# A change to a kernel

A Trainium2 kernel in raw Bass. Each change is traced through the code before it is run; then its result is given, and at the end why.

## The inputs

From the reference program:

~~~python
kernel_name = 'mk_gnn_resnorm_d2_gnn_r8_77a32c'
~~~

The reference program's inputs, by name, type and shape:

~~~text
x: float32 [6250, 128]
src: int32 [200000]
dst: int32 [200000]
edge_attr_128: float32 [200000, 128]
L0_gnn_msg_W1: float32 [384, 128]
L0_gnn_msg_b1: float32 [128]
L0_gnn_msg_W2: float32 [128, 128]
L0_gnn_msg_b2: float32 [128]
L0_gnn_upd_W1: float32 [256, 128]
L0_gnn_upd_b1: float32 [128]
L0_gnn_upd_W2: float32 [128, 128]
L0_gnn_upd_b2: float32 [128]
L0_gnn_ln_gamma: float32 [128]
L0_gnn_ln_beta: float32 [128]
L1_gnn_W1: float32 [256, 128]
L1_gnn_b1: float32 [128]
L1_gnn_W2: float32 [128, 128]
L1_gnn_b2: float32 [128]
~~~

## The kernel

This version passes the check below. Parts that the changes do not touch are left out, as marked.

~~~python
import numpy as np
import concourse.bass as bass
from concourse import mybir
from contextlib import ExitStack
F32, BF16, F16, I32 = mybir.dt.float32, mybir.dt.bfloat16, mybir.dt.float16, mybir.dt.int32
ALU = mybir.AluOpType
ACT = mybir.ActivationFunctionType
AX = mybir.AxisListType
N_NODES, N_EDGES, D = 6250, 200000, 128
P = 128
QT, GQ = 4, 7
GT = QT * GQ
GE = GT * P
GROUPS = -(-N_EDGES // GE)
TILES = GROUPS * GT
QUADS = GROUPS * GQ
EP = TILES * P
NB = -(-N_NODES // P)
NP_ = NB * P
NW = NP_ + P
SPREAD = -(-(EP - N_EDGES) // (NP_ - N_NODES))
W0 = 20
WIN = [(0, W0), (2, 10), (5, 12), (8, 12)]
AB = 25
A2 = 2 * AB
ROFF = [A2 * sum(w for _, w in WIN[:j]) for j in range(QT)]
# ... lines 27 to 32 stand in the diff
CH = 7
CHUNKS = NB // CH
CN = CH * P
HN = CN // 2
SW = D + 1
SWP = 132
EPS = 1e-5
SKIP = 8192
def bass_gnn_two_layers(nc, x_nm, xT, eT, src_pt, dst_pt, src_row, dst_row, dst_first, dst_last,
# ... lines 42 to 45 left out
    P_d = dram("P_d", (NP_, D), F32)
    Q_d = dram("Q_d", (NW, 3 * D), BF16)
    rel_d = dram("rel_d", (EP,), BF16)
    A_d = dram("A_d", (GROUPS, P, NB * P), BF16)
    acc_d = dram("acc_d", (NW, SWP), F32)
    x1_d = dram("x1_d", (NP_, D), F32)
    deg_d = dram("deg_d", (NP_,), F32)
    rdeg_d = dram("rdeg_d", (NP_,), F32)
    with ExitStack() as top:
        def sem(name, ctx=top):
            return ctx.enter_context(nc.semaphore(name))
        def sb(name, shape, dt=F32, ctx=top):
            return ctx.enter_context(nc.sbuf_tensor(name, shape, dt))
        sumT = sb("sumT", [P, NW])
        deg = sb("deg", [P, NW])
        flag = sb("flag", [1, 1], I32)
        offs = sb("offs", [1, QUADS], I32)
        gbase = sb("gbase", [1, GROUPS], I32)
# ... lines 64 to 69 stand in the diff
        eps_col = sb("eps_col", [P, 1])
        u1a, wagg, bagg, u2 = sb("u1a", [P, D]), sb("wagg", [P, D]), sb("bagg", [1, D]), sb("u2", [P, D])
        ub1_sb, ub2bc, gbc, bbc = sb("ub1_sb", [P, 1]), sb("ub2bc", [P, D]), sb("gbc", [P, D]), sb("bbc", [P, D])
        with ExitStack() as both:
# ... lines 74 to 81 stand in the diff
            i_in = [sem(f"i_in{k}") for k in range(2)]
            names = locals()
            run_parts(nc, (build_prepare, build_edges), ("", ""), lambda n: sem(n, both), names)
        with ExitStack() as ctx:
            build_nodes(nc, ctx, lambda n: sem(n, ctx), lambda n, s, d=F32: sb(n, s, d, ctx), locals())
# ... lines 87 to 109 left out
        @block.vector
        def _(dve):
            for part in parts:
                part["vector"](dve)
def build_prepare(nc, ctx, sem, sb, v):
# ... lines 115 to 120 stand in the diff
    b1bc = sb("b1bc", [P, D])
    RP, RQ = 98, 4
    RC = RQ * QT * P
    R_i, RB_i, relR = sb("R_i", [RP, RC + 1], I32), sb("RB_i", [RP, RQ], I32), sb("relR", [RP, RC], BF16)
    falls = sb("falls", [RP, RC], BF16)
# ... lines 126 to 132 stand in the diff
    PR, QR = 4, 4
    Pst = [sb(f"Pst{i}", [P, CH, D]) for i in range(PR)]
    qf = [sb(f"qf{i}", [P, CH, D]) for i in range(2)]
    qr = [sb(f"qr{i}", [P, CH, D]) for i in range(2)]
    Qst = [sb(f"Qst{i}", [P, CH, 3, D], BF16) for i in range(QR)]
    zeros = sb("zeros", [P, 3 * D], BF16)
    ps_p, ps_q = ([ctx.enter_context(nc.psum_tensor(f"ps_{n}{i}", [P, 8, D], F32)) for i in range(2)] for n in "pq")
    w_in, b_in, t_in, r_in, s_in = sem("w_in"), sem("b_in"), sem("t_in"), sem("rows_in"), sem("s_in")
    u_in, wt, flag_ready, weights_ready = sem("u_in"), sem("wt"), sem("flag_ready"), sem("weights_ready")
    x_in = [sem(f"x_in{i}") for i in range(CHUNKS)]
    made, dv, p_mm, q_mm, p_out, q1_out, q2_out, r_out, q3_out, qf_out = (
        sem(n) for n in ("made", "dv", "p_mm", "q_mm", "p_out", "q1_out", "q2_out", "r_out", "q3_out", "qf_out"))
    rel_ready, bad_ready, bad_sum, st_z, st_r = (
        sem(n) for n in ("rel_ready", "bad_ready", "bad_sum", "st_z", "st_r"))
    st_p = [sem(f"st_p{i}") for i in range(PR)]
    st_q = [sem(f"st_q{i}") for i in range(QR)]
    def sync(sp):
        sp.dma_start(wab[:], v["mW1"][0:2 * D, :].rearrange("(c k) n -> k c n", c=2)).then_inc(w_in, 16)
        sp.dma_start(b1bc[:], v["mb1"].partition_broadcast(P)).then_inc(b_in, 16)
# ... lines 152 to 154 left out
        rows = v["dst_row"]
        sp.dma_start(R_i[:], bass.AP(rows.tensor, rows.offset, [[RC, RP], [1, RC + 1]])).then_inc(r_in, 16)
# ... lines 157 to 161 left out
        for to, a in ((v["ub2bc"], v["ub2"]), (v["gbc"], v["gamma"]), (v["bbc"], v["beta"])):
            sp.dma_start(to[:], a.partition_broadcast(P)).then_inc(u_in, 16)
        sp.wait_ge(made, 5)
        sp.dma_start(Q_d[NP_:NW, :], zeros[:]).then_inc(st_z, 16)
# ... lines 166 to 169 left out
        sp.wait_ge(rel_ready, 1)
        sp.dma_start(rel_d.rearrange("(r c) -> r c", c=RC), relR[:]).then_inc(st_r, 16)
        for c in range(CHUNKS):
            sp.wait_ge(q3_out, c + 1)
            sp.dma_start(Q_d[c * CN:(c + 1) * CN, :].rearrange("(p j) n -> p j n", j=CH),
# ... lines 175 to 181 stand in the diff
                sp.dma_start(v["first_i0"][:], v["dst_first"][0:GT].partition_broadcast(P)).then_inc(v["i_in"][0], 16)
    def gpsimd(pool):
        pool.iota(pid_i[:], [[0, 1]], base=0, channel_multiplier=1).then_inc(made, 1)
        pool.iota(iota[:], [[1, 1000]], base=0, channel_multiplier=0, allow_small_or_imprecise_dtypes=True).then_inc(made, 1)
# ... lines 186 to 191 stand in the diff
        pool.memset(v["deg"][0:1, :], 0.0).then_inc(made, 1)
        pool.wait_ge(made, 6)
        for m in (ident, identb):
            pool.affine_select(out=m[:], in_=m[:], compare_op=ALU.not_equal, fill=1.0, base=0,
                               pattern=[[-1, P]], channel_multiplier=1).then_inc(made, 1)
# ... lines 197 to 199 left out
        for c in range(GT):
            q, t = divmod(c, QT)
            pool.indirect_dma_start(v["gath"][:, q, t * D:(t + 1) * D], None, P_d,
                                    bass.IndirectOffsetOnAxis(ap=v["src_i"][0][:, c:c + 1], axis=0)).then_inc(v["g_in"][q], 16)
    def tensor(pe):
        pe.wait_ge(w_in, 16)
        def table(c, half):
            ps, done, free = ((ps_p, p_mm, p_out), (ps_q, q_mm, qf_out))[half]
# ... lines 208 to 210 left out
            for j in range(CH):
                nodes = xT_sb[:, c * CN:(c + 1) * CN].rearrange("k (p j) -> k j p", j=CH)[:, j, :]
                last = nc.tensor.matmul(ps[c % 2][:, j, :], nodes, wab[:, half, :], start=True, stop=True)
# ... lines 214 to 217 left out
        for half in range(2):
            for c in range(2, CHUNKS):
                table(c, half)
        pe.wait_ge(u_in, 160)
        pe.wait_ge(made, 8)
        nc.tensor.matmul(ps_p[1][:, 0, :], mw2[:], ident[:], is_transpose=True, start=True, stop=True).then_inc(wt, 1)
# ... lines 224 to 230 left out
    def scalar(act):
        firsts, lasts = v["dst_first"], v["dst_last"]
        with nc.allow_non_contiguous_dma(reason="one word for each quad"):
            act.dma_start(RB_i[:], firsts[0:TILES].rearrange("(r q t) -> r q t", q=RQ, t=QT)[:, :, 0]).then_inc(r_in, 16)
        act.dma_start(F_i[:], bass.AP(firsts.tensor, firsts.offset, [[GT, GROUPS], [1, GT + 1]])).then_inc(t_in, 16)
        act.dma_start(L_i[:], lasts.rearrange("(g t) -> g t", t=GT)).then_inc(t_in, 16)
        act.dma_start(F1_i[:], firsts[0:TILES].rearrange("(a t) -> a t", a=1)).then_inc(t_in, 16)
        act.dma_start(v["src_i"][0][:], v["src_pt"][:, 0:GT]).then_inc(s_in, 16)
        def copy_p(c):
# ... lines 240 to 242 left out
            nc.scalar.activation(Pst[c % PR][:], ps_p[c % 2][:, 0:CH, :], ACT.Copy).then_inc(p_out, 1)
        def first_part(c):
# ... lines 245 to 247 left out
            nc.scalar.activation(Qst[c % QR][:, :, 0, :], qf[c % 2][:], ACT.Copy).then_inc(q1_out, 1)
        def second_part(c):
            act.wait_ge(r_out, c + 1)
            nc.scalar.activation(Qst[c % QR][:, :, 1, :], qr[c % 2][:], ACT.Copy).then_inc(q2_out, 1)
# ... lines 252 to 264 left out
        nc.scalar.activation(mw2T[:], ps_p[1][:, 0, :], ACT.Copy).then_inc(wt, 1)
        act.wait_ge(wt, 3)
        nc.scalar.activation(v["wagg"][:], ps_p[1][:, 1, :], ACT.Copy)
        nc.scalar.activation(v["bagg"][:], ps_p[1][0:1, 2, :], ACT.Copy).then_inc(weights_ready, 1)
    def vector(dve):
        n = [0]
        def link(ins):
            n[0] += 1
            ins.then_inc(dv, 1)
            dve.wait_ge(dv, n[0])
        V = nc.vector
        def checks():
            link(V.memset(bad1[:], 0.0))
            V.memset(bad[:], 0.0)
            dve.wait_ge(r_in, 32)
            rows4 = lambda t: t.rearrange("p (q e) -> p q e", q=RQ)
            V.tensor_tensor(rows4(relR[:]), rows4(R_i[:, 0:RC]),
                            RB_i[:].unsqueeze(2).broadcast_to([RP, RQ, QT * P]), ALU.subtract).then_inc(rel_ready, 1)
            link(V.tensor_tensor(falls[:], R_i[:, 0:RC], R_i[:, 1:RC + 1], ALU.is_gt))
            V.reduce_sum(bad1[0:RP, 0:1], falls[:], AX.X)
            dve.wait_ge(t_in, 48)
            F = F_i[:, 0:GT]
            q3 = lambda t: t.rearrange("p (q t) -> p q t", t=QT)
            Fq = q3(F)[:, :, 0:1].broadcast_to([GROUPS, GQ, QT])
            V.tensor_tensor(q3(dF[:]), q3(F), Fq, ALU.subtract)
            link(V.tensor_tensor(q3(dL[:]), q3(L_i[:]), Fq, ALU.subtract))
            for j, (w0, w) in enumerate(WIN):
                V.tensor_scalar(q3(bad[:, 0, :])[:, :, j], q3(dF[:])[:, :, j], float(w0), None, ALU.is_lt)
                V.tensor_scalar(q3(bad[:, 1, :])[:, :, j], q3(dL[:])[:, :, j], float(w0 + w - 1), None, ALU.is_gt)
            last = V.tensor_tensor(bad[:, 2, :], F_i[:, 1:GT + 1], F, ALU.is_le)
            link(last)
            off = q3(F)[:, :, 0]
            V.tensor_tensor(dF[:, 0:GQ], off, F_i[:, 0:1].broadcast_to([GROUPS, GQ]), ALU.subtract)
# ... lines 298 to 303 stand in the diff
            V.reduce_sum(bad1[0:GROUPS, 1:2], bad[:].rearrange("p a t -> p (a t)"), AX.X).then_inc(bad_ready, 1)
# ... lines 305 to 315 stand in the diff
            if i == 2:
                checks()
            if i < CHUNKS:
                dve.wait_ge(q_mm, i + 1)
                if i >= 2:
                    dve.wait_ge(r_out, i - 1)
                V.tensor_tensor(qf[i % 2][:], ps_q[i % 2][:, 0:CH, :],
                                b1bc[:].unsqueeze(1).broadcast_to([P, CH, D]), ALU.add).then_inc(qf_out, 1)
            if 1 <= i <= CHUNKS:
# ... lines 325 to 328 left out
                V.tensor_tensor(qr[c % 2][:], qf[c % 2][:], Qst[c % QR][:, :, 0, :], ALU.subtract).then_inc(r_out, 1)
            if i >= 2:
                c = i - 2
                dve.wait_ge(q2_out, c + 1)
                V.tensor_tensor(Qst[c % QR][:, :, 2, :], qr[c % 2][:], Qst[c % QR][:, :, 1, :], ALU.subtract).then_inc(q3_out, 1)
# ... lines 334 to 346 left out
def build_edges(nc, ctx, sem, sb, v):
    flag, offs, gbase, qbase, force_general = v["flag"], v["offs"], v["gbase"], v["qbase"], v["force_general"]
    pid, ident, identb, iota, wc = v["pid"], v["ident"], v["identb"], v["iota"], v["wc"]
    sumT, deg = v["sumT"], v["deg"]
    gath, src_i, g_in = v["gath"], v["src_i"], v["g_in"]
# ... lines 352 to 388 stand in the diff
        with eng.Fori(0, (GROUPS - 2) // 2) as i:
            group(i, 1)
            group(i + 1, 0)
# ... lines 392 to 411 stand in the diff
                         counts[k][:, 0:NB, :].rearrange("p a d -> p (a d)")).then_inc(c_out[k], 16)
# ... lines 413 to 425 stand in the diff
            for g in (GROUPS - 2, GROUPS - 1):
                store(g, g % 2)
            for k in range(2):
                sp.wait_ge(c_out[k], 16 * (GROUPS // 2))
        fork(sp, flag, fast, gen["sync"], force_general)
    def gpsimd(pool):
        v["settled"](pool)
        turn = sem("turn")
        def group(half, k):
            g = 2 * half + k
            pool.wait_ge(s_in[k], 16 * (half + k))
            pool.sem_inc(turn, 1)
            for q in range(GQ):
                pool.wait_ge(pre_add, (g - 1) * GQ + q + 1)
                pool.sem_inc(turn, 1)
                for t in range(QT):
                    c = q * QT + t
                    pool.indirect_dma_start(
                        gath[:, q, t * D:(t + 1) * D], None, v["P_d"],
                        bass.IndirectOffsetOnAxis(ap=src_i[k][:, c:c + 1], axis=0)).then_inc(g_in[q], 16)
        def fast():
            loop(pool, lambda: None, group, lambda: group(GROUPS // 2 - 1, 1))
        fork(pool, flag, fast, gen["gpsimd"], force_general)
    def vector(dve):
        v["settled"](dve)
        V = nc.vector
        def make_keys(half, k, first=False):
            g = 2 * half + k
            if not (first and k == 0):
                dve.wait_ge(s_in[k], 16 * (half + k))
            dve.wait_ge(i_in[k], 32 * (half + 1))
            D3 = dst_i[k][:]
            Fg = first_i[k][:, 0:1].broadcast_to([P, GT])
            Fq = first_i[k][:].rearrange("p (q t) -> p q t", t=QT)[:, :, 0:1].broadcast_to([P, GQ, QT])
            V.tensor_tensor(rel_g[k][:], D3, Fg, ALU.subtract)
            V.tensor_tensor(rel_q[:].rearrange("p (q t) -> p q t", t=QT), D3.rearrange("p (q t) -> p q t", t=QT),
                            Fq, ALU.subtract)
            V.tensor_scalar(blk_i[:], src_i[k][:], 7, None, ALU.arith_shift_right)
            V.tensor_scalar(low_i[:], src_i[k][:], P - 1, None, ALU.bitwise_and).then_inc(dv, 1)
            dve.wait_ge(dv, g + 1)
            V.tensor_copy(low[k][:], low_i[:])
# ... lines 467 to 494 stand in the diff
            last.then_inc(onehots, 1)
        def add(s, q, k, g, first=False):
            x = (k + q) % 2
            dve.wait_ge(pre_mm, s + 1)
            dve.wait_ge(g_in[q], 16 * QT * (g + 1))
            if not first:
# ... lines 501 to 511 stand in the diff
            nxt = (half, 1) if k == 0 else (half + 1, 0)
# ... lines 513 to 538 stand in the diff
        fork(dve, flag, fast, gen["vector"], force_general)
    def tensor(pe):
        v["settled"](pe)
        T = nc.tensor
        def products(s, q, k, half, first=False):
            x = (k + q) % 2
# ... lines 545 to 558 stand in the diff
            pe.wait_ge(onehots, s + 1)
            if not first:
                pe.wait_ge(cnt_copy, s - 1)
            for b in range(2):
                o = ps_cnt[x][:, b, 0:AB * W0].rearrange("p (a d) -> p a d", d=W0)
                for j, (w0, w) in enumerate(WIN):
                    r = edgeK[x][:, ROFF[j] + b * AB * w:ROFF[j] + (b + 1) * AB * w].rearrange("p (a d) -> p a d", d=w)
                    last = T.matmul(o[:, :, w0:w0 + w], edgeL[x][:, j, :], r, start=(j == 0),
                                    stop=(j == QT - 1 and q == 0))
            if q > 0:
                pe.wait_ge(carried, g * (GQ - 1) + q)
                for b in range(2):
                    o = ps_cnt[x][:, b, 0:AB * W0].rearrange("p (a d) -> p a d", d=W0)
                    last = T.matmul(o[:, :, 0:1], identb[:], carry[x][:, b * AB:(b + 1) * AB].unsqueeze(2),
                                    start=False, stop=True)
            last.then_inc(cnt_mm, 1)
# ... lines 575 to 590 stand in the diff
                s = g * GQ + q
                if q < GQ - 1:
                    products(s + 1, q + 1, k, half, first and q == 0)
                elif not last:
                    half1, k1 = (half, 1) if k == 0 else (half + 1, 0)
                    products(s + 1, 0, k1, half1)
                sums(s, q, k, g, first)
                if q < GQ - 1:
# ... lines 599 to 613 stand in the diff
        A = nc.scalar
        act_turn = sem("act_turn")
        def copy_counts(s, q, k, g, off, off_next):
            x = (k + q) % 2
            if q == 0:
                act.wait_ge(prepared, g + 1)
            act.wait_ge(cnt_mm, s + 1)
            act.sem_inc(act_turn, 1)
            A.activation(counts[k][:].rearrange("p (b a) d -> p b a d", b=2)[:, :, :, bass.ds(off, W0)],
                         ps_cnt[x][:, :, 0:AB * W0].rearrange("p b (a d) -> p b a d", d=W0),
                         ACT.Copy).then_inc(cnt_copy, 1)
            if q < GQ - 1:
                act.wait_ge(cnt_copy, s + 1)
                act.sem_inc(act_turn, 1)
                A.activation(carry[1 - x][:].unsqueeze(2), counts[k][:, :, bass.ds(off_next, 1)],
                             ACT.Copy).then_inc(carried, 1)
        def activate(s, q, k, first):
            x = (k + q) % 2
            act.wait_ge(pre_add, s + 1)
# ... lines 633 to 643 stand in the diff
                         for q in range(1, GQ)]
            for q in range(GQ):
# ... lines 646 to 657 stand in the diff
    bad = eng.value_load(flag[0:1, 0:1], min_val=0, max_val=1)
    if force_general is None:
        fast()
        return
    with eng.If(bad == (2 if force_general else 0)):
# ... lines 663 to 665 left out
def general_path(nc, ctx, sem, sb, v, layer, e_buf, ps_a, ps_b):
    ident, wc, acc_d = v["ident"], v["wc"], v["acc_d"]
    L = f"{layer}"
# ... lines 669 to 671 left out
    before = sb("g_before" + L, [P, P])
# ... lines 673 to 676 left out
    rows = sb("g_rows" + L, [P, D])
    q_rows = sb("g_q_rows" + L, [P, 3 * D], BF16)
    old = sb("g_old" + L, [P, SWP])
    new = sb("g_new" + L, [P, SWP])
    hm = sb("g_h" + L, [P, SWP])
    back = sb("g_back" + L, [P, SWP])
    ld = {n: sem(f"g_ld_{n}" + L) for n in ("e", "src", "dst", "dsts")}
    ga = {n: sem(f"g_ga_{n}" + L) for n in ("rows", "q", "old")}
# ... lines 685 to 688 left out
    def sync(sp):
# ... lines 690 to 695 left out
        with sp.Fori(0, TILES) as t:
            sp.wait_ge(done, t + 1)
            if layer == 0:
                sp.dma_start(e_buf[:, 0:P], v["eT"][:, bass.ds(t * P, P)]).then_inc(ld["e"], 16)
            with nc.allow_non_contiguous_dma(reason="one index for each partition"):
                sp.dma_start(src_c[:], v["src_row"][bass.ds(t * P, P)].rearrange("(p a) -> p a", a=1)).then_inc(ld["src"], 16)
                sp.dma_start(dst_c[:], v["dst_row"][bass.ds(t * P, P)].rearrange("(p a) -> p a", a=1)).then_inc(ld["dst"], 16)
            sp.dma_start(dst_r[:], v["dst_row"][bass.ds(t * P, P)].partition_broadcast(P)).then_inc(ld["dsts"], 16)
        sp.wait_ge(done, TILES + 1)
        with sp.Fori(0, NB) as b:
            sp.wait_ge(bc, b + 1)
            sp.dma_start(back[:], acc_d[bass.ds(b * P, P), :]).then_inc(bk, 16)
    def gpsimd(pool):
# ... lines 709 to 712 left out
        pool.affine_select(out=before[:], in_=before[:], compare_op=ALU.is_ge, fill=1.0, base=0,
                           pattern=[[1, P]], channel_multiplier=-1).then_inc(mk, 1)
        table = v["P_d"] if layer == 0 else v["x1_d"]
        at = lambda c: bass.IndirectOffsetOnAxis(ap=c, axis=0)
        pool.wait_ge(zr, 16 * (NW // P + layer))
        pool.sem_inc(done, 1)
        with pool.Fori(0, TILES) as t:
            pool.wait_ge(ld["src"], 16 * (t + 1))
            pool.wait_ge(ld["dst"], 16 * (t + 1))
            pool.sem_inc(turn, 1)
            if layer == 0:
                pool.indirect_dma_start(rows[:], None, table, at(src_c[:, 0:1])).then_inc(ga["rows"], 16)
                pool.indirect_dma_start(q_rows[:], None, v["Q_d"], at(dst_c[:, 0:1])).then_inc(ga["q"], 16)
            else:
                pool.indirect_dma_start(hm[:, 0:D], None, table, at(src_c[:, 0:1])).then_inc(ga["rows"], 16)
            pool.indirect_dma_start(old[:], None, acc_d, at(dst_c[:, 0:1])).then_inc(ga["old"], 16)
            pool.wait_ge(vm, DVE_STEPS * (t + 1))
            pool.sem_inc(turn, 1)
# ... lines 731 to 733 left out
            pool.sem_inc(done, 1)
    def vector(dve):
        V = nc.vector
        dve.wait_ge(mk, 2)
        with dve.Fori(0, TILES) as t:
            k = [0]
            def link(ins):
                k[0] += 1
                ins.then_inc(vm, 1)
                dve.wait_ge(vm, DVE_STEPS * t + k[0])
# ... lines 744 to 746 left out
            link(V.tensor_copy(dst_f[:], dst_c[:]))
            link(V.tensor_scalar(same[:], dst_r[:], dst_f[:, 0:1], None, ALU.is_equal))
            link(V.tensor_tensor(tmp[:], same[:], before[:], ALU.mult))
            link(V.reduce_sum(dup[:], tmp[:], AX.X))
            link(V.tensor_scalar(dup[:], dup[:], 1.0, float(SKIP), ALU.min, ALU.mult))
            link(V.tensor_tensor(row_to[:], dup[:], dst_f[:], ALU.add))
            dve.wait_ge(ga["old"], 16 * (t + 1))
            if layer == 0:
                dve.wait_ge(ga["rows"], 16 * (t + 1))
                dve.wait_ge(ga["q"], 16 * (t + 1))
                dve.wait_ge(pm, 2 * t + 1)
                V.tensor_tensor(tmp[:], ps_a[:, 0:D], rows[:], ALU.add).then_inc(sm, 1)
                for part in range(3):
                    dve.wait_ge(sm, 4 * t + part + 1)
                    V.tensor_tensor(tmp[:], tmp[:], q_rows[:, part * D:(part + 1) * D], ALU.add).then_inc(sm, 1)
# ... lines 762 to 764 left out
            V.tensor_tensor(new[:, 0:SW], ps_b[:, 0:SW], old[:, 0:SW], ALU.add).then_inc(vm, 1)
    def scalar(act):
        act.sem_inc(bc, 1)
# ... lines 768 to 771 left out
        with act.Fori(0, NB) as b:
            act.wait_ge(pm, (2 - layer) * TILES + b + 1)
            last = nc.scalar.activation(v["sumT"][:, bass.ds(b * P, P)], ps_a[:, 0:P], ACT.Copy)
            if layer == 0:
                last = nc.scalar.activation(v["deg"][0:1, bass.ds(b * P, P)], ps_a[0:1, P:2 * P], ACT.Copy)
            last.then_inc(bc, 1)
    def tensor(pe):
        T = nc.tensor
        with pe.Fori(0, TILES) as t:
            if layer == 0:
                pe.wait_ge(ld["e"], 16 * (t + 1))
                T.matmul(ps_a[:, 0:D], e_buf[:, 0:P], wc[:], start=True, stop=True).then_inc(pm, 1)
                pe.wait_ge(bt, t + 1)
            else:
                pe.wait_ge(ga["rows"], 16 * (t + 1))
            pe.wait_ge(vm, DVE_STEPS * t + DVE_STEPS - 1)
            T.matmul(ps_b[:, 0:SW], same[:], hm[:, 0:SW], start=True, stop=True).then_inc(pm, 1)
        with pe.Fori(0, NB) as b:
            pe.wait_ge(bk, 16 * (b + 1))
            T.matmul(ps_a[:, 0:P], back[:, 0:D], ident[:], is_transpose=True, start=True, stop=True)
            T.matmul(ps_a[0:1, P:2 * P], back[:, D:SW], ident[:], start=True, stop=True).then_inc(pm, 1)
            pe.wait_ge(bc, b + 2)
    return dict(sync=sync, gpsimd=gpsimd, vector=vector, scalar=scalar, tensor=tensor, bc=bc)
def build_nodes(nc, ctx, sem, sb, v):
    x1 = sb("x1", [P, NB, D])
    x1T = sb("x1T", [P, NP_])
# ... lines 798 to 804 left out
def blocks(c):
    return slice(c * CH, (c + 1) * CH)
def load_chunk(ap, c):
    return ap[c * CN:(c + 1) * CN, :].rearrange("(j p) n -> p j n", p=P)
def row_stats(V, link, z, st, mv, c):
    for j in range(c * CH, (c + 1) * CH):
        last = V.bn_stats(st[:, j % CH, :], z[:, j, :])
    link(last)
    for j in range(c * CH, (c + 1) * CH):
        last = V.bn_aggr(mv[:, j, :], st[:, j % CH, :])
# ... lines 815 to 817 left out
def scale_shift(V, link, sd, mv, rs, shift, c):
    link(V.reciprocal(rs[:, blocks(c)], sd[:, blocks(c)]))
    return V.scalar_tensor_tensor(shift[:, blocks(c)], mv[:, blocks(c), 0], -1.0, rs[:, blocks(c)], ALU.mult, ALU.mult)
def update_0(nc, ctx, sem, sb, v):
    sumT, deg, ident = v["sumT"], v["deg"], v["ident"]
# ... lines 823 to 845 left out
    stat1, x_norm, x_hi, x_lo, t_mm, t_cp, dv, dg_io, dg_ready = (
        sem(f"u0_{n}") for n in ("stat1", "x_norm", "x_hi", "x_lo", "t_mm", "t_cp", "dv", "dg_io", "dg_ready"))
    def sync(sp):
        for c in range(CHUNKS):
# ... lines 850 to 856 left out
            if c == 2:
                sp.dma_start(v["deg_d"].rearrange("(a n) -> a n", a=1), deg[0:1, 0:NP_]).then_inc(dg_io, 16)
# ... lines 859 to 864 left out
                sp.dma_start(v["b2bc"][:], v["b2"].partition_broadcast(P)).then_inc(v["l1_in"], 16)
        if v["force_general"] is not True:
            with sp.If(sp.value_load(v["flag"][0:1, 0:1], min_val=0, max_val=1) == 0):
# ... lines 868 to 871 left out
    def transpose(pe, c):
        T = nc.tensor
# ... lines 874 to 876 left out
        for j in range(CH):
            last = T.matmul(ps_t[:, j // 4, (j % 4) * D:(j % 4 + 1) * D], x1[:, c * CH + j, :], ident[:],
                            is_transpose=True, start=True, stop=True)
        last.then_inc(t_mm, 1)
    def tensor(pe):
        T = nc.tensor
        def hidden(c):
            if c >= 2:
                pe.wait_ge(h_act, c - 1)
            cols = [slice(c * CN + i * HN, c * CN + (i + 1) * HN) for i in range(2)]
            for i in range(2):
                T.matmul(ps_h[c % 2][:, i, 0:HN], wagg[:], sumT[:, cols[i]], start=True, stop=False)
                T.matmul(ps_h[c % 2][:, i, 0:HN], bagg[:], deg[0:1, cols[i]], start=False, stop=False)
            pe.wait_ge(xT_in[c % 2], 16 * (c // 2 + 1))
            for i in range(2):
                last = T.matmul(ps_h[c % 2][:, i, 0:HN], u1a[:], xT_c[c % 2][:, i * HN:(i + 1) * HN], start=False, stop=True)
# ... lines 893 to 911 left out
    def scalar(act):
        A = nc.scalar
        for i in range(CHUNKS + 4):
            if i < CHUNKS:
# ... lines 916 to 918 left out
                A.activation(hT_c[i % 2][:], ps_h[i % 2][:, :, 0:HN], ACT.Silu, bias=ub1[:, 0:1]).then_inc(h_act, 1)
# ... lines 920 to 931 left out
            if i >= 4:
                c = i - 4
                act.wait_ge(x_norm, c + 1)
                A.activation(x1h[:, blocks(c), 0, :], x1[:, blocks(c), :], ACT.Copy).then_inc(x_hi, 1)
                act.wait_ge(t_mm, c + 1)
                A.activation(x1T[:, c * CN:c * CN + 4 * P], ps_t[:, 0, :], ACT.Copy)
                A.activation(x1T[:, c * CN + 4 * P:(c + 1) * CN], ps_t[:, 1, 0:3 * P], ACT.Copy).then_inc(t_cp, 1)
    def gpsimd(pool):
# ... lines 940 to 942 left out
        for i in range(CHUNKS + 4):
            if i < CHUNKS:
# ... lines 945 to 948 left out
                G.tensor_tensor(x_c[i % R][:], x_c[i % R][:], bc(ub2bc), ALU.add).then_inc(x_ready, 1)
            if 1 <= i <= CHUNKS:
                c = i - 1
                pool.wait_ge(norm1, c + 1)
                G.tensor_tensor(z[:, blocks(c), :], z[:, blocks(c), :], bc(gbc), ALU.mult).then_inc(scaled, 1)
            if i >= 4:
                c = i - 4
                pool.wait_ge(x_hi, c + 1)
                G.tensor_tensor(x1h[:, blocks(c), 1, :], x1[:, blocks(c), :], x1h[:, blocks(c), 0, :], ALU.subtract).then_inc(x_lo, 1)
    def vector(dve):
        V = nc.vector
        n = [0]
        def link(ins):
            n[0] += 1
            ins.then_inc(dv, 1)
            dve.wait_ge(dv, n[0])
        for i in range(CHUNKS + 3):
            if 1 <= i <= CHUNKS:
                dve.wait_ge(sd_ok[0], i)
                scale_shift(V, link, sd[0], mv[0], rs[0], shift, i - 1).then_inc(stat1, 1)
            if i < CHUNKS:
# ... lines 970 to 973 left out
                V.tensor_tensor(z[:, i * CH + 4:(i + 1) * CH, :], ps_y[:, 1, 0:3 * D].rearrange("p (j n) -> p j n", n=D),
                                x_c[i % R][:, 4:CH, :], ALU.add).then_inc(z_add, 1)
                dve.wait_ge(z_add, i + 1)
                row_stats(V, link, z, st, mv[0], i).then_inc(var_ok[0], 1)
            if 2 <= i < CHUNKS + 2:
                c = i - 2
                dve.wait_ge(scaled, c + 1)
                V.tensor_tensor(z[:, blocks(c), :], z[:, blocks(c), :], xbeta[c % RB][:], ALU.add).then_inc(added, 1)
# ... lines 982 to 984 left out
                row_stats(V, link, z, st, mv[1], c).then_inc(var_ok[1], 1)
# ... lines 986 to 998 left out
def sums_1(nc, ctx, sem, sb, v):
    RING = 4
    A_c = [v["A_c0"]] + [sb(f"A_c{r}", [P, NB * P], BF16) for r in range(1, RING)]
    sumT, gbase, x1h = v["sumT"], v["gbase"], v["x1h"]
# ... lines 1003 to 1010 left out
    def load_rdeg(sp):
        sp.wait_ge(v["h_mm"], CHUNKS)
        sp.dma_start(v["deg"][:, 0:NP_], v["rdeg_d"].partition_broadcast(P)).then_inc(v["rdeg_in"], 16)
# ... lines 1014 to 1020 left out
    def sync(sp):
        def fast():
# ... lines 1023 to 1029 left out
            with sp.Fori(0, GROUPS // RING - 1) as i:
                for r in range(RING):
                    g = RING * i + r
                    sp.wait_ge(agg_mm, g + 1)
                    sp.dma_start(A_c[r][:], v["A_d"][bass.ds(g + RING, 1), :, :].rearrange("a p c -> (a p) c")).then_inc(a_in[r], 16)
        fork(sp, v["flag"], fast, general("sync"), v["force_general"])
    def tensor(pe):
        def group(i, r, first=False):
# ... lines 1038 to 1049 left out
        def fast():
# ... lines 1051 to 1055 left out
            pe.wait_ge(agg_add, GROUPS + 1)
# ... lines 1057 to 1061 left out
    def vector(dve):
        def fast():
            dve.wait_ge(v["h_mm"], CHUNKS)
            nc.vector.memset(sumT[:], 0.0).then_inc(agg_add, 1)
            with dve.Fori(0, GROUPS // RING) as i:
                for r in range(RING):
                    g = RING * i + r
                    base = dve.value_load(gbase[0:1, bass.ds(g, 1)], min_val=0, max_val=NP_ - 1)
                    dve.wait_ge(agg_mm, g + 1)
                    dve.wait_ge(agg_add, g + 1)
                    nc.vector.tensor_tensor(sumT[:, bass.ds(base, GW)], ps[r][:, 0:GW], sumT[:, bass.ds(base, GW)],
                                            ALU.add).then_inc(agg_add, 1)
# ... lines 1074 to 1076 left out
    def gpsimd(pool):
# ... lines 1078 to 1080 left out
        fork(pool, v["flag"], lambda: pool.wait_ge(agg_add, GROUPS + 1), all_sums, v["force_general"])
    return dict(sync=sync, tensor=tensor, scalar=scalar, gpsimd=gpsimd, vector=vector)
def update_1(nc, ctx, sem, sb, v):
    sumT, rdeg = v["sumT"], v["deg"]
# ... lines 1085 to 1092 left out
    dv, scaled, h_mm, h_act, y_mm, z_add, var_ok, sd_ok, stat, normed, stored = (
        sem(f"u1_{n}") for n in ("dv", "scaled", "h_mm", "h_act", "y_mm", "z_add", "var_ok", "sd_ok", "stat", "normed",
# ... lines 1095 to 1100 left out
    def gpsimd(pool):
        pool.wait_ge(v["rdeg_in"], 16)
        for c in range(CHUNKS):
            cols = slice(c * CN, (c + 1) * CN)
            nc.gpsimd.tensor_tensor(sumT[:, cols], sumT[:, cols], rdeg[:, cols], ALU.mult).then_inc(scaled, 1)
    def tensor(pe):
        T = nc.tensor
        pe.wait_ge(v["l1_in"], 64)
        def hidden(c, half):
# ... lines 1110 to 1113 left out
            for i in range(2):
                cols = slice(c * CN + i * HN, c * CN + (i + 1) * HN)
# ... lines 1116 to 1152 left out
    def vector(dve):
        V = nc.vector
        n = [0]
        def link(ins):
            n[0] += 1
            ins.then_inc(dv, 1)
            dve.wait_ge(dv, n[0])
        def finish(c):
            dve.wait_ge(sd_ok, c + 1)
            scale_shift(V, link, sd, mv, rs, shift, c).then_inc(stat, 1)
        for c in range(CHUNKS):
# ... lines 1164 to 1172 left out
            row_stats(V, link, z, st, mv, c).then_inc(var_ok, 1)
# ... lines 1174 to 1209 left out
~~~

## The check

Each version is built for the chip and then run in the instruction-level simulator with its race detector on. The run must end, and the outputs must be finite and agree with the reference within bounds. A version can fail by a data race, a semaphore race, a deadlock, NaN or inf, wrong values, a read of memory that it has not written, or a refusal by the build. The simulator fills memory that was never written with NaN and refuses most reads of bytes that still belong to an earlier tile. The race detector takes semaphore waits and drains, with what follows from them, as order. Queue order serves between TensorE's matmuls and transposes, except in the row-tile case below; on another engine it does not order a compute instruction's write after an earlier compute instruction's read, whatever the distance. It also counts as data races, when nothing orders them, two engines on one PSUM bank and 32-partition quadrant, reads included; two matmuls from different row tiles of one tiling mode into one bank and quadrant; and two Pool instructions in which different Q7 cores both read or both write the same 16 partitions, the cores being counted from each operand's start partition. A wait on an engine's compute instruction covers its earlier compute instructions. Most reads of SBUF or PSUM bytes last written under another tensor's name are refused, padding included.

## Change 1, to the kernel above

~~~diff
--- before.py
+++ after.py
@@ -27,6 +27,8 @@
 RCOLS = ROFF[-1] + A2 * WIN[-1][1]
 GW = 120
 QW = 32
+WN = 40
+NLO = [max(0, 16 * q - 10) for q in range(GQ)]
 KQ = 3 * QW
 LASTQ = P - W0
 CLEARED = 96
@@ -64,6 +66,8 @@
         qbase = sb("qbase", [1, QUADS], I32)
         ident = sb("ident", [P, P])
         identb = sb("identb", [P, P], BF16)
+        zrow = sb("zrow", [1, 2 * P], BF16)
+        onesb = sb("onesb", [P, P], BF16)
         pid_i, pid = sb("pid_i", [P, 1], I32), sb("pid", [P, 1])
         iota = sb("iota", [P, 1000], F16)
         wc = sb("wc", [P, D])
@@ -74,8 +78,8 @@
             gath = sb("gath", [P, GQ, QT * D], F32, both)
             src_i = [sb(f"src_i{k}", [P, GT], I32, both) for k in range(2)]
             eT0 = sb("eT0", [P, GE], F32, both)
-            rel_b = sb("rel_b", [KQ, GE], BF16, both)
-            r_in = sem("r_in")
+            rel_b0 = sb("rel_b0", [KQ, GE], BF16, both)
+            r_in = [sem(f"r_in{k}", both) for k in range(2)]
             dst_i0, first_i0 = sb("dst_i0", [P, GT], I32, both), sb("first_i0", [P, GT], I32, both)
             g_in = [sem(f"g_in{q}") for q in range(GQ)]
             e_in = [sem(f"e_in{k}") for k in range(2)]
@@ -115,6 +119,7 @@
     P_d, Q_d, rel_d = v["P_d"], v["Q_d"], v["rel_d"]
     pid_i, pid, ident, identb, iota = v["pid_i"], v["pid"], v["ident"], v["identb"], v["iota"]
     flag, offs, gbase, qbase = v["flag"], v["offs"], v["gbase"], v["qbase"]
+    zrow, onesb = v["zrow"], v["onesb"]
     wab = sb("wab", [P, 2, D])
     mw2, mw2T, u1b, mb2c = sb("mw2", [P, D]), sb("mw2T", [P, D]), sb("u1b", [P, D]), sb("mb2c", [P, 1])
     xT_sb = sb("xT_sb", [P, NP_])
@@ -126,7 +131,7 @@
     F_i, L_i = sb("F_i", [GROUPS, GT + 1], I32), sb("L_i", [GROUPS, GT], I32)
     F1_i = sb("F1_i", [1, TILES], I32)
     dF, dL = sb("dF", [GROUPS, GT]), sb("dL", [GROUPS, GT])
-    bad = sb("bad", [GROUPS, 5, GT])
+    bad = sb("bad", [GROUPS, 6, GT])
     bad1 = sb("bad1", [P, 2])
     ones_col = sb("ones_col", [P, 1])
     orow = sb("orow", [1, QUADS])
@@ -175,7 +180,7 @@
                          Qst[c % QR][:].rearrange("p j t n -> p j (t n)")).then_inc(st_q[c % QR], 16)
             if c == 1:
                 sp.wait_ge(st_r, 16)
-                sp.dma_start(v["rel_b"][:], rel_d[0:GE].partition_broadcast(KQ)).then_inc(v["r_in"], 16)
+                sp.dma_start(v["rel_b0"][:], rel_d[0:GE].partition_broadcast(KQ)).then_inc(v["r_in"][0], 16)
             if c == 3:
                 sp.dma_start(v["eT0"][:], v["eT"][:, 0:GE]).then_inc(v["e_in"][0], 16)
                 sp.dma_start(v["dst_i0"][:], v["dst_pt"][:, 0:GT]).then_inc(v["i_in"][0], 16)
@@ -186,6 +191,8 @@
         pool.memset(ident[:], 0.0).then_inc(made, 1)
         pool.memset(identb[:], 0.0).then_inc(made, 1)
         pool.memset(zeros[:], 0.0).then_inc(made, 1)
+        pool.memset(zrow[:], 0.0)
+        pool.memset(onesb[:], 1.0)
         pool.memset(v["eps_col"][:], EPS)
         pool.memset(ones_col[:], 1.0)
         pool.memset(v["sumT"][:], 0.0)
@@ -298,6 +305,14 @@
             V.tensor_tensor(dL[:, 1:GQ], off[:, 1:GQ], off[:, 0:GQ - 1], ALU.subtract)
             link(V.tensor_tensor(dL[:, GQ:GQ + 1], L_i[:, GT - 1:GT], F_i[:, 0:1], ALU.subtract))
             V.tensor_scalar(bad[:, 3, 1:GQ], dL[:, 1:GQ], float(W0 - 1), None, ALU.is_gt)
+            V.tensor_tensor(dL[:, 2 * GQ:3 * GQ], q3(L_i[:])[:, :, QT - 1], F_i[:, 0:1].broadcast_to([GROUPS, GQ]),
+                            ALU.subtract).then_inc(dv, 1)
+            n[0] += 1
+            dve.wait_ge(dv, n[0])
+            for q in range(GQ):
+                V.tensor_scalar(bad[:, 5, q:q + 1], dF[:, q:q + 1], float(NLO[q]), None, ALU.is_lt)
+                V.tensor_scalar(bad[:, 5, GQ + q:GQ + q + 1], dL[:, 2 * GQ + q:2 * GQ + q + 1], float(NLO[q] + WN - 1), None,
+                                ALU.is_gt)
             V.tensor_scalar(bad[:, 4, 0:1], dL[:, GQ:GQ + 1], float(GW - 1), None, ALU.is_gt)
             V.tensor_scalar(bad[:, 4, 1:2], dF[:, GQ - 1:GQ], float(LASTQ), None, ALU.is_gt)
             link(V.tensor_scalar(bad[:, 4, 2:3], dF[:, GQ - 1:GQ], float(CLEARED - W0), None, ALU.is_lt))
@@ -305,11 +320,13 @@
             F1 = F1_i[:].rearrange("p (g q t) -> p g q t", q=GQ, t=QT)[:, :, :, 0]
             link(V.tensor_tensor(orow[:].rearrange("p (g q) -> p g q", q=GQ), F1,
                                  F1[:, :, 0:1].broadcast_to([1, GROUPS, GQ]), ALU.subtract))
-            V.tensor_scalar(offs[:], orow[:], 0.0, float(LASTQ), ALU.max, ALU.min)
+            link(V.tensor_scalar(offs[:], orow[:], 0.0, float(LASTQ), ALU.max, ALU.min))
             V.tensor_scalar(gbase[:], F1[:, :, 0], 0.0, float(NP_ - 1), ALU.max, ALU.min)
-            V.tensor_scalar(qbase[:].rearrange("p (g q) -> p g q", q=GQ), F1, 0.0, float(NP_ - 1), ALU.max, ALU.min)
+            link(V.tensor_scalar(orow[:].rearrange("p (g q) -> p g q", q=GQ), F1, 0.0, float(NP_ - 1), ALU.max, ALU.min))
+            V.tensor_scalar(qbase[:], orow[:], 3.0, None, ALU.mult)
         dve.wait_ge(made, 1)
-        link(V.tensor_scalar(pid_i[:], pid_i[:], QW - 1, None, ALU.bitwise_and))
+        link(V.tensor_scalar(pid_i[:], pid_i[:], 171.0, None, ALU.mult))
+        link(V.tensor_scalar(pid_i[:], pid_i[:], 9, None, ALU.arith_shift_right))
         V.tensor_copy(pid[:], pid_i[:])
         dve.wait_ge(b_in, 16)
         for i in range(CHUNKS + 2):
@@ -352,37 +369,38 @@
     eT = [v["eT0"], sb("eT1", [P, GE])]
     dst_i = [v["dst_i0"], sb("dst_i1", [P, GT], I32)]
     first_i = [v["first_i0"], sb("first_i1", [P, GT], I32)]
-    nodeE = [sb(f"nodeE{k}", [KQ, GE], BF16) for k in range(2)]
+    rel_b = [v["rel_b0"], sb("rel_b1", [KQ, GE], BF16)]
+    nodeE = [sb(f"nodeE{k}", [KQ, QT * P], BF16) for k in range(2)]
     Qw = [sb(f"Qw{k}", [KQ, GQ, D], BF16) for k in range(2)]
     rel_g = [sb(f"rel_g{k}", [P, GT]) for k in range(2)]
     rel_q = sb("rel_q", [P, GT])
     blk_i, low_i = sb("blk_i", [P, GT], I32), sb("low_i", [P, GT], I32)
     key = [sb(f"key{k}", [P, GT]) for k in range(2)]
     low = [sb(f"low{k}", [P, GT]) for k in range(2)]
-    edgeN = [sb(f"edgeN{k}", [P, QT, P]) for k in range(2)]
+    edgeN = [sb(f"edgeN{k}", [P, QT, WN]) for k in range(2)]
+    edgeB = [sb(f"edgeB{k}", [P, QT, WN], BF16) for k in range(2)]
     edgeL = [sb(f"edgeL{k}", [P, QT, P], BF16) for k in range(2)]
     edgeK = [sb(f"edgeK{k}", [P, RCOLS], BF16) for k in range(2)]
     pre = [sb(f"pre{k}", [P, QT * D]) for k in range(2)]
-    h = [sb(f"h{k}", [P, QT, D + 2]) for k in range(2)]
+    h = [sb(f"h{k}", [P, QT, D]) for k in range(2)]
     counts = [sb(f"counts{k}", [P, A2, P], BF16) for k in range(2)]
     carry = [sb(f"carry{k}", [P, A2], BF16) for k in range(2)]
-    sumS = sb("sumS", [P, SWP])
     ps_pre = [ctx.enter_context(nc.psum_tensor(f"ps_pre{k}", [P, QT * D], F32)) for k in range(2)]
     ps_cnt = [ctx.enter_context(nc.psum_tensor(f"ps_cnt{k}", [P, 2, 512], F32)) for k in range(2)]
     ps_sum = [ctx.enter_context(nc.psum_tensor(f"ps_sum{k}", [P, 512], F32)) for k in range(2)]
-    TR = 2 * P
-    e_in, i_in, r_in, rel_b = v["e_in"], v["i_in"], v["r_in"], v["rel_b"]
+    zrow, onesb = v["zrow"], v["onesb"]
+    e_in, i_in, r_in = v["e_in"], v["i_in"], v["r_in"]
     s_in = [sem(f"s_in{k}") for k in range(2)]
     q_in = [sem(f"q_in{k}") for k in range(2)]
     c_out = [sem(f"c_out{k}") for k in range(2)]
     prepared = sem("prepared")
+    nodes = sem("nodes")
     onehots = sem("onehots")
     pre_mm, cnt_mm, sum_mm = sem("pre_mm"), sem("cnt_mm"), sem("sum_mm")
     pre_add, silu, cnt_copy = sem("pre_add"), sem("silu"), sem("cnt_copy")
     carried = sem("carried")
-    sum_copy, sum_tr, sum_add = sem("sum_copy"), sem("sum_tr"), sem("sum_add")
+    sum_add = sem("sum_add")
     dv = sem("key_parts")
-    h_ones = sem("h_ones")
     gen = general_path(nc, ctx, sem, sb, v, 0, eT[0], ps_pre[0], ps_sum[0])
     def loop(eng, first, group, last):
         first()
@@ -392,20 +410,19 @@
         last()
     def sync(sp):
         v["settled"](sp)
+        Q3 = v["Q_d"].rearrange("r (t n) -> (r t) n", t=3)
         def load_window(g, k):
             for q in range(GQ):
-                base = sp.value_load(qbase[0:1, bass.ds(g * GQ + q, 1)], min_val=0, max_val=NP_ - 1)
-                rows = v["Q_d"][bass.ds(base, QW), :].rearrange("r (t n) -> t r n", t=3)
-                for t in range(3):
-                    sp.dma_start(Qw[k][t * QW:(t + 1) * QW, q, :], rows[t]).then_inc(q_in[k], 16)
+                base = sp.value_load(qbase[0:1, bass.ds(g * GQ + q, 1)], min_val=0, max_val=3 * NP_ - 3)
+                sp.dma_start(Qw[k][:, q, :], Q3[bass.ds(base, KQ), :]).then_inc(q_in[k], 16)
         def load(g, k):
             sp.dma_start(src_i[k][:], v["src_pt"][:, bass.ds(g * GT, GT)]).then_inc(s_in[k], 16)
             sp.dma_start(dst_i[k][:], v["dst_pt"][:, bass.ds(g * GT, GT)]).then_inc(i_in[k], 16)
             sp.dma_start(first_i[k][:], v["dst_first"][bass.ds(g * GT, GT)].partition_broadcast(P)).then_inc(i_in[k], 16)
             load_window(g, k)
             sp.dma_start(eT[k][:], v["eT"][:, bass.ds(g * GE, GE)]).then_inc(e_in[k], 16)
-        def load_rel(g):
-            sp.dma_start(rel_b[:], v["rel_d"][bass.ds(g * GE, GE)].partition_broadcast(KQ)).then_inc(r_in, 16)
+        def load_rel(g, k):
+            sp.dma_start(rel_b[k][:], v["rel_d"][bass.ds(g * GE, GE)].partition_broadcast(KQ)).then_inc(r_in[k], 16)
         def store(g, k):
             sp.wait_ge(cnt_copy, g * GQ + GQ)
             sp.dma_start(v["A_d"][bass.ds(g, 1), :, :].rearrange("a p c -> (a p) c"),
@@ -413,13 +430,12 @@
         def fast():
             load_window(0, 0)
             load(1, 1)
-            sp.wait_ge(prepared, 1)
-            load_rel(1)
+            load_rel(1, 1)
             with sp.Fori(0, (GROUPS - 2) // 2) as i:
                 for k in range(2):
                     g = 2 * i + k
-                    sp.wait_ge(prepared, g + 2)
-                    load_rel(g + 2)
+                    sp.wait_ge(nodes, g * GQ + GQ)
+                    load_rel(g + 2, k)
                     sp.wait_ge(sum_mm, g * GQ + GQ)
                     load(g + 2, k)
                     store(g, k)
@@ -467,28 +483,30 @@
             kq, bq, rq = (t[:].rearrange("p (q t) -> p q t", t=QT) for t in (key[k], blk_i, rel_q))
             for j, (w0, w) in enumerate(WIN):
                 V.scalar_tensor_tensor(kq[:, :, j], bq[:, :, j], float(w), rq[:, :, j], ALU.mult, ALU.add)
-        def expand(k, cols):
-            return V.tensor_scalar(nodeE[k][:, cols], rel_b[:, cols], pid[0:KQ, 0:1], None, ALU.is_equal)
-        def expand_first(half, k, early=False):
-            g = 2 * half + k
-            if not early:
-                dve.wait_ge(pre_mm, (g - 1) * GQ)
-            dve.wait_ge(r_in, 16 * (g + 1))
-            expand(k, slice(0, GE // 2))
-        def expand_rest(half, k, early=False):
-            expand(k, slice(GE // 2, GE))
+        def clear(half, k, early=False):
             if not early:
                 dve.wait_ge(c_out[k], 16 * half)
             V.memset(counts[k][:, :, CLEARED:P], 0.0).then_inc(prepared, 1)
+        def expand(s, q, k, half, first=False):
+            x = (k + q) % 2
+            if q == 0:
+                dve.wait_ge(r_in[k], 16 * (half + 1))
+            if not first:
+                dve.wait_ge(pre_mm, s - 1)
+            V.tensor_scalar(nodeE[x][:], rel_b[k][:, q * QT * P:(q + 1) * QT * P], pid[0:KQ, 0:1], None,
+                            ALU.is_equal).then_inc(nodes, 1)
         def hots(s, q, k, first=False):
             x = (k + q) % 2
             if not first:
                 dve.wait_ge(sum_mm, s - 1)
                 dve.wait_ge(cnt_mm, s - 1)
             c = slice(q * QT, (q + 1) * QT)
-            io = iota[:, 0:P].unsqueeze(1).broadcast_to([P, QT, P])
-            V.tensor_tensor(edgeN[x][:], io, rel_g[k][:, c].unsqueeze(2).broadcast_to([P, QT, P]), ALU.is_equal)
-            V.tensor_tensor(edgeL[x][:], io, low[k][:, c].unsqueeze(2).broadcast_to([P, QT, P]), ALU.is_equal)
+            io = iota[:, NLO[q]:NLO[q] + WN].unsqueeze(1).broadcast_to([P, QT, WN])
+            rel = rel_g[k][:, c].unsqueeze(2).broadcast_to([P, QT, WN])
+            V.tensor_tensor(edgeN[x][:], io, rel, ALU.is_equal)
+            V.tensor_tensor(edgeB[x][:], io, rel, ALU.is_equal)
+            for j in range(QT):
+                V.tensor_scalar(edgeL[x][:, j, :], iota[:, 0:P], low[k][:, q * QT + j:q * QT + j + 1], None, ALU.is_equal)
             for j, (w0, w) in enumerate(WIN):
                 last = V.tensor_scalar(edgeK[x][:, ROFF[j]:ROFF[j] + A2 * w], iota[:, w0:w0 + A2 * w],
                                        key[k][:, q * QT + j:q * QT + j + 1], None, ALU.is_equal)
@@ -501,11 +519,11 @@
                 dve.wait_ge(silu, s - 1)
             V.tensor_tensor(pre[x][:], ps_pre[x][:], gath[:, q, :], ALU.add).then_inc(pre_add, 1)
         def add_sums(g, k):
-            dve.wait_ge(sum_tr, g + 2)
+            dve.wait_ge(sum_mm, (g + 1) * GQ)
             dve.wait_ge(sum_add, g + 1)
             base = dve.value_load(gbase[0:1, bass.ds(g, 1)], min_val=0, max_val=NP_ - 1)
-            V.tensor_tensor(sumT[:, bass.ds(base, P)], ps_sum[k][:, TR:TR + P], sumT[:, bass.ds(base, P)], ALU.add)
-            V.tensor_tensor(deg[0:1, bass.ds(base, P)], ps_sum[k][0:1, TR + P:TR + 2 * P], deg[0:1, bass.ds(base, P)],
+            V.tensor_tensor(sumT[:, bass.ds(base, P)], ps_sum[k][:, 0:P], sumT[:, bass.ds(base, P)], ALU.add)
+            V.tensor_tensor(deg[0:1, bass.ds(base, P)], ps_sum[k][0:1, P:2 * P], deg[0:1, bass.ds(base, P)],
                             ALU.add).then_inc(sum_add, 1)
         def group(half, k, first=False, last=False):
             g = 2 * half + k
@@ -513,26 +531,26 @@
             for q in range(GQ):
                 s = g * GQ + q
                 add(s, q, k, g, first and q < 2)
+                if q < GQ - 2:
+                    expand(s + 2, q + 2, k, half)
+                elif not last:
+                    expand(s + 2, q + 2 - GQ, nxt[1], nxt[0])
                 if q < GQ - 1:
                     hots(s + 1, q + 1, k, first and q == 0)
                 elif not last:
-                    dve.wait_ge(prepared, g + 2)
                     hots(s + 1, 0, 1 - k)
-                if not last and q in (2, 3, 4):
-                    if q == 2:
-                        make_keys(*nxt)
-                    else:
-                        (expand_first, expand_rest)[q - 3](*nxt, early=first)
-                if q == 5 and not first:
+                if not last and q == 2:
+                    make_keys(*nxt)
+                if not last and q == 3:
+                    clear(*nxt, early=first)
+                if q == 1 and not first:
                     add_sums(g - 1, 1 - k)
         def fast():
-            for k in range(2):
-                V.memset(h[k][:, :, D:D + 2], 1.0).then_inc(h_ones, 1)
             dve.sem_inc(sum_add, 1)
             make_keys(0, 0, first=True)
-            expand_first(0, 0, early=True)
-            expand_rest(0, 0, early=True)
-            dve.wait_ge(prepared, 1)
+            clear(0, 0, early=True)
+            expand(0, 0, 0, 0, True)
+            expand(1, 1, 0, 0, True)
             hots(0, 0, 0, True)
             loop(dve, lambda: group(0, 0, first=True), group, lambda: group(GROUPS // 2 - 1, 1, last=True))
             add_sums(GROUPS - 1, 1)
@@ -545,14 +563,14 @@
             if q == 0:
                 pe.wait_ge(e_in[k], 16 * (half + 1))
                 pe.wait_ge(q_in[k], 3 * GQ * 16 * (half + 1))
-                pe.wait_ge(prepared, 2 * half + k + 1)
+            pe.wait_ge(nodes, s + 1)
             if not first:
                 pe.wait_ge(pre_add, s - 1)
             for t in range(QT):
                 e0 = (q * QT + t) * P
                 o = ps_pre[x][:, t * D:(t + 1) * D]
                 T.matmul(o, eT[k][:, e0:e0 + P], wc[:], start=True, stop=False)
-                last = T.matmul(o, nodeE[k][:, e0:e0 + P], Qw[k][:, q, :], start=False, stop=True)
+                last = T.matmul(o, nodeE[x][:, t * P:(t + 1) * P], Qw[k][:, q, :], start=False, stop=True)
             last.then_inc(pre_mm, 1)
         def count(s, q, k, g, first=False):
             x = (k + q) % 2
@@ -575,16 +593,17 @@
         def sums(s, q, k, g, first=False):
             x = (k + q) % 2
             pe.wait_ge(silu, s + 1)
-            if q == 0 and not first:
-                pe.wait_ge(sum_add, g)
+            if q == 0:
+                if not first:
+                    pe.wait_ge(sum_add, g)
+                T.matmul(ps_sum[k][:, 0:2 * P], zrow[:, 0:P], zrow[:], start=True, stop=False)
+            cols = slice(NLO[q], NLO[q] + WN)
             for t in range(QT):
-                last = T.matmul(ps_sum[k][:, 0:SW], edgeN[x][:, t, :], h[x][:, t, 0:SW],
-                                start=(q == 0 and t == 0), stop=(q == GQ - 1 and t == QT - 1))
+                T.matmul(ps_sum[k][:, cols], h[x][:, t, :], edgeN[x][:, t, :], start=False, stop=True, skip_group_check=True)
+            for t in range(QT):
+                last = T.matmul(ps_sum[k][:, P + NLO[q]:P + NLO[q] + WN], onesb[:], edgeB[x][:, t, :], start=False, stop=True,
+                                skip_group_check=True)
             last.then_inc(sum_mm, 1)
-        def transpose_sums(g, k):
-            pe.wait_ge(sum_copy, g + 1)
-            T.matmul(ps_sum[k][:, TR:TR + P], sumS[:, 0:D], ident[:], is_transpose=True, start=True, stop=True)
-            T.matmul(ps_sum[k][0:1, TR + P:TR + 2 * P], sumS[:, D:SW], ident[:], start=True, stop=True).then_inc(sum_tr, 1)
         def group(half, k, first=False, last=False, second=False):
             g = 2 * half + k
             for q in range(GQ):
@@ -599,15 +618,10 @@
                     count(s + 1, q + 1, k, g, first and q == 0)
                 elif not last:
                     count(s + 1, 0, k1, g + 1)
-                if q == 1 and not first:
-                    transpose_sums(g - 1, 1 - k)
         def fast():
-            pe.sem_inc(sum_tr, 1)
-            pe.wait_ge(h_ones, 2)
             products(0, 0, 0, 0, True)
             count(0, 0, 0, 0, True)
             loop(pe, lambda: group(0, 0, first=True), group, lambda: group(GROUPS // 2 - 1, 1, last=True))
-            transpose_sums(GROUPS - 1, 1)
         fork(pe, flag, fast, gen["tensor"], force_general)
     def scalar(act):
         v["settled"](act)
@@ -633,11 +647,6 @@
             if not first:
                 act.wait_ge(sum_mm, s - 1)
             A.activation(h[x][:, :, 0:D], pre[x][:].rearrange("p (t n) -> p t n", n=D), ACT.Silu).then_inc(silu, 1)
-        def copy_sums(g, k, first):
-            act.wait_ge(sum_mm, (g + 1) * GQ)
-            if not first:
-                act.wait_ge(sum_tr, g + 1)
-            A.activation(sumS[:, 0:SW], ps_sum[k][:, 0:SW], ACT.Copy).then_inc(sum_copy, 1)
         def group(half, k, first=False, last=False):
             g = 2 * half + k
             off = [0] + [act.value_load(offs[0:1, bass.ds(g * GQ + q, 1)], min_val=0, max_val=LASTQ)
@@ -646,12 +655,8 @@
                 s = g * GQ + q
                 activate(s, q, k, first and q < 2)
                 copy_counts(s, q, k, g, off[q], off[q + 1] if q < GQ - 1 else None)
-                if q == 1 and not first:
-                    copy_sums(g - 1, 1 - k, False)
         def fast():
-            act.wait_ge(h_ones, 2)
             loop(act, lambda: group(0, 0, first=True), group, lambda: group(GROUPS // 2 - 1, 1, last=True))
-            copy_sums(GROUPS - 1, 1, False)
         fork(act, flag, fast, gen["scalar"], force_general)
     return dict(sync=sync, tensor=tensor, scalar=scalar, gpsimd=gpsimd, vector=vector)
 def fork(eng, flag, fast, general, force_general):
~~~

### Trace

1. The diff, hunk by hunk.
 - Constants: adds WN=40 and NLO = [0, 6, 22, 38, 54, 70, 86].
 - Top buffers: adds `zrow` [1,256] BF16 and `onesb` [P,P] BF16.
 - Shared buffers: `rel_b` becomes `rel_b0`, and `r_in` becomes two semaphores.
 - Prepare: `bad` goes from 5 to 6 rows, and the first rel load goes to `rel_b0` and `r_in[0]`. Two Pool memsets are added, a window check fills `bad[:, 5]`, `qbase` is scaled by 3, and `pid` becomes p*171>>9.
 - Edge buffers: `rel_b1`, smaller `nodeE`, narrow `edgeN`, new `edgeB`, `h` without ones columns. `sumS`, `sum_copy`, `sum_tr` and `h_ones` go; `nodes` comes.
 - SP: `load_window` issues one DMA per quad instead of three, and `load_rel` alternates buffers on `nodes`.
 - DVE: `expand` per quad, `clear`, new `hots`, `add_sums` on `sum_mm`.
 - PE: `products` waits on `nodes`; `sums` writes transposed sums directly into `ps_sum`; the transposes go.
 - ACT: `copy_sums` and the `h_ones` wait go.

2. Prepare, new Pool memsets. `pool.memset(zrow[:], 0.0)` and the `onesb` one carry no increment, but `pool.memset(v["deg"][0:1, :], 0.0).then_inc(made, 1)` follows on Pool, and a wait on it covers them. The shown count `made` stays as before (6 by the deg memset). Both names are written before PE could read them, given `settled`, whose body is left out.

3. Prepare, the window check. Does the write of `dL[:, 2*GQ:3*GQ]` (columns 14..20) follow the WIN compares that read `dL`? `link(last)` after those compares waits on `dv`, so yes. The next `bad[:, 3, 1:GQ]` compare reads columns 1..6 only. The new instruction increments `dv` and `n[0]` together, then waits, so the counter stays in step with `link`. The writes to `bad[:, 5, ...]` cover columns 0..13, the rest are zero from the memset, and `link(V.tensor_scalar(bad[:, 4, 2:3] ...))` stands between them and the sum.

4. Prepare, `orow`, `qbase` and `pid`. The first use of `orow` feeds `offs`, now linked, so the second write of `orow` comes after that read. It is linked too before `qbase` reads it. `qbase` = 3*base, at most 3*6271 = 18813, the `max_val` of the new value_load. For p=95, 95*171 = 16245, and 16245>>9 = 31; p=3 gives 513>>9 = 1; p=2 gives 342>>9 = 0. So partition p holds p//3, matching rows of `(r t)` order. The two `pid_i` steps are each linked.

5. SP, the window load. `Q3` is `Q_d` viewed as (NW*3) rows of D. Rows base*3 .. base*3+95 reach at most 18908, below 3*6400 = 19200, so it stays inside. Destination `Qw[k][:, q, :]` is [96, 128], the source [96, 128]. Shapes agree. The increments: `sp.dma_start(Qw[k][:, q, :], Q3[bass.ds(base, KQ), :]).then_inc(q_in[k], 16)`, one per q, so 7*16 = 112 per window.

6. Who waits on `q_in`? The only printed wait is PE's in `products`, a context line: `pe.wait_ge(q_in[k], 3 * GQ * 16 * (half + 1))`. For half=0 that is 3*7*16 = 336. Before the change each q issued three DMAs of 16, giving 336 exactly. Now the first window gives 112. Does anything else raise `q_in[0]`? It is created in this builder, and `load_window` is the only printed site that increments it. `fast` on SP calls `load_window(0, 0)`, then `load(1, 1)`, which raises `q_in[1]` to 112, then `load_rel(1, 1)`.

7. Could a later load top `q_in[0]` up? In the first loop trip, k=0, g=0: `sp.wait_ge(nodes, g * GQ + GQ)` asks for 7. DVE raises `nodes` by `expand(0, 0, ...)` and `expand(1, 1, ...)`, so to 2, then in `group` goes to `add(0, ...)`, whose first line is `dve.wait_ge(pre_mm, s + 1)`, i.e. 1. `pre_mm` is raised only by PE's `products`, which stands at the `q_in[0]` wait. Even past that, `load(2, 0)` needs `sum_mm` at 7, also from PE. So SP waits on DVE, DVE on PE, and PE on SP.

8. The other engines at that point. ACT in `activate(0)` waits `pre_add` 1, which DVE raises only after `pre_mm`. Pool in `group` waits for `s_in` and then `pre_add`. Neither can release PE. The cycle does not depend on timing or data, as long as the fast branch runs; a group flagged bad would send every group the general way, but the check of step 3 is the intended guard for drawn inputs and the earlier kernel carried the same branch.

9. Is there something met before that, at build time? SBUF: `nodeE` shrinks from 2*7168 to 2*1024 bytes per partition while `rel_b1` adds 7168, `edgeN` shrinks from 2*2048 to 2*640, and `sumS` goes; `zrow` and `onesb` add 768, `edgeB` 2*320. The edge phase's total falls. The new matmuls pair like dtypes: `h` with `edgeN` in F32, `onesb` with `edgeB` and `zrow` with `zrow` in BF16. Outputs lie within columns 0..255 of one 2 KiB bank: the largest of the narrow ones is 128+86+40 = 254. No illegal operand appears.

10. A race before the stall? `expand(0)` and `expand(1)` write `nodeE[0]` and `nodeE[1]`, with `rel_b[0]` loaded under `r_in[0]` at 16. `pid` was written in prepare. `load_rel(1, 1)` writes `rel_b1` fresh, and its reader is not reached. `hots(0)` writes `edgeN[0]`, `edgeB[0]`, `edgeL[0]`, `edgeK[0]` from `rel_g`, `low` and `key`. Those readings follow `make_keys` on DVE with `clear` and two expands between; the last `key` lines run before them, and no printed wait on their completion follows: the old `dve.wait_ge(prepared, 1)` is removed. Is order lost? `hots` reads `key[0]` and `low[0]` written earlier on the same engine. The engine page says a same-engine read-after-write needs a semaphore or one intervening op; several intervene here (the memset and two expands). The check as stated names only a write after an earlier read as unordered by queue, so this is not a clear race.

11. The rest of the design, had it run. The zeroing matmul with `start=True` over columns 0..255 clears the bank's bits and sets those columns, and later `start=False` matmuls add. This matches the accumulation rule in the Trainium skill's page "PSUM — Partial Sum Buffer". `add_sums(g-1)` at q=1 waits `sum_mm` at g*GQ, and PE's next use of that bank waits `sum_add`. `nodes` >= s+1 is met by `expand` two quads ahead, and `expand`'s `pre_mm` wait of s-1 covers the reader of quad s-2. These waits close.

12. Weighing. The stale factor 3 in the PE wait against 112 increments per window stops PE at its first `products`, on every schedule. SP, DVE, ACT and Pool then wait behind it. The possible same-engine order of step 10 is weaker and uncertain. The forecast is a deadlock in the first group of the edge phase.

Verdict before the run: it deadlocks (chance of passing: 3 in 100).

### Result

The version failed with a data race.

~~~text
RaceCondition: Single-core race (core 0)
READ(low0) without proper synchronization with prior op WRITE(low0) which is DVE instruction #74, but this READ is only synchronized with DVE instructions through #73.
Prior Instruction I-3413 : DVE TensorCopy wait:S[key_parts]>=1 out=[dt.float32@low0_set:[[28, 128], [1, 28]]] in=[dt.int32@low_i_set:[[28, 128], [1, 28]]] 
Current Instruction I-3424 : DVE TensorScalarPtr out=[dt.bfloat16@edgeL0_set:[[512, 128], [1, 128]]] in=[dt.float16@iota_set:[[1000, 128], [1, 128]], dt.float32@low0_set:[[28, 128], [1, 1]]] op0=AluOpType.is_equal reverse0=False op1=AluOpType.bypass reverse1=False apply_transpose=False is_tensor_scalar_addr=False is_scalar_tensor_tensor=False is_tensor_tensor_scan=False negate_second_output=False 
~~~

## Why change 1 failed

Another version passed the same check. Against the failing version:

~~~diff
--- before.py
+++ after.py
@@ -538,6 +538,7 @@
                 if q < GQ - 1:
                     hots(s + 1, q + 1, k, first and q == 0)
                 elif not last:
+                    dve.wait_ge(prepared, g + 2)
                     hots(s + 1, 0, 1 - k)
                 if not last and q == 2:
                     make_keys(*nxt)
@@ -551,6 +552,7 @@
             clear(0, 0, early=True)
             expand(0, 0, 0, 0, True)
             expand(1, 1, 0, 0, True)
+            dve.wait_ge(prepared, 1)
             hots(0, 0, 0, True)
             loop(dve, lambda: group(0, 0, first=True), group, lambda: group(GROUPS // 2 - 1, 1, last=True))
             add_sums(GROUPS - 1, 1)
@@ -562,7 +564,7 @@
             x = (k + q) % 2
             if q == 0:
                 pe.wait_ge(e_in[k], 16 * (half + 1))
-                pe.wait_ge(q_in[k], 3 * GQ * 16 * (half + 1))
+                pe.wait_ge(q_in[k], GQ * 16 * (half + 1))
             pe.wait_ge(nodes, s + 1)
             if not first:
                 pe.wait_ge(pre_add, s - 1)
@@ -596,7 +598,7 @@
             if q == 0:
                 if not first:
                     pe.wait_ge(sum_add, g)
-                T.matmul(ps_sum[k][:, 0:2 * P], zrow[:, 0:P], zrow[:], start=True, stop=False)
+                T.matmul(ps_sum[k][:, 0:2 * P], zrow[:, 0:P], zrow[:], start=True, stop=True)
             cols = slice(NLO[q], NLO[q] + WN)
             for t in range(QT):
                 T.matmul(ps_sum[k][:, cols], h[x][:, t, :], edgeN[x][:, t, :], start=False, stop=True, skip_group_check=True)
~~~

The message names `I-3413`, the `TensorCopy` that is `V.tensor_copy(low[k][:], low_i[:])`, as DVE #74. The reader is `I-3424`, the first `edgeL` compare in `hots(0, 0, 0, True)`, which takes `low[k]` as its `[128, 1]` scalar. The last wait on a DVE increment ahead of the reader is `dve.wait_ge(dv, g + 1)`, and it stands before the copy; the `r_in[k]` wait in `expand` comes between the two, but it covers a DMA issued in prepare and not the copy. The `dv` wait covers DVE through #73, the `low_i` instruction that increments `dv`, so #74 lies outside it.

Before the change `dve.wait_ge(prepared, 1)` stood ahead of `hots(0, 0, 0, True)`. The memset that increments `prepared` comes after the copy on DVE, and a wait on it covers earlier instructions. The change removed that wait, and `dve.wait_ge(prepared, g + 2)` ahead of the next group's `hots`. Hunks 1 and 2 restore both, which orders the copy, and the `key` writes too. This is a cure.

The rule is the check's: semaphore waits and drains make order, and queue order serves only TensorE. The Vector engine page measured stale `[P,1]` scalars between consecutive DVE ops and says one intervening op removes that. Four `key` writes, the memset, two `expand` compares and the `edgeN` and `edgeB` compares intervene here, so on that measurement this read is only the checker's objection (not run on a chip).

The trace in hindsight. Step 10 found the pair and dropped it. It saw that "the old `dve.wait_ge(prepared, 1)` is removed", then closed on the page's remark about one intervening op and on reading the check as treating only a write after an earlier read as unordered. The check states that waits and drains are the order and that queue order serves between TensorE instructions. A DVE read after a DVE write therefore needs a wait too. Listing the last wait on a DVE increment before `hots`, on `dv`, and asking whether it comes after the `low` copy would have shown the gap.

Step 12 then ranked the stall first. DVE reaches `hots(0, 0, 0, True)` before `add`, whose `pre_mm` wait blocks it, so the race is met earlier.

Steps 6 and 7 are right: 7*16 = 112 against 336 would stall PE (not run, since the race ended the run). The passing version does not have this fault; hunk 3 makes the wait `GQ * 16 * (half + 1)`. In step 3 the `bad[:, 3, 1:GQ]` compare precedes the new write, not follows it.

To carry over. When a change removes or moves a semaphore wait, list every earlier write on the same Vector queue that it covered, and check that Vector has, after each such write and before its first reader, a remaining wait on an increment of that write or of a later Vector compute instruction, a wait on another engine's increment made after that engine waited for one of these, or a drain; under this check intervening instructions do not count.
